# A change to a kernel

A Trainium2 kernel in Tile. Each change is traced through the code before it is run; then its result is given, and at the end why.

## The inputs

From the reference program:

~~~python
kernel_name = 'mk_cond_seq_d4_seqx_r4_7ec04a'
~~~

The reference program's inputs, by name, type and shape:

~~~text
x: float32 [4, 512, 256]
condB_gatescore: float32 [4]
itok_B_0_15: int32 [4]
itok_B_0_7: int32 [4]
itok_B_34_63: int32 [4]
fside_Bx16xSxS_0: float32 [4, 16, 512, 512]
mask_Bx1xSxS_bk0: bool [4, 1, 512, 512]
L0_cond_Wq: float32 [256, 256]
L0_cond_bq: float32 [256]
L0_cond_Wk: float32 [256, 256]
L0_cond_bk: float32 [256]
L0_cond_Wv: float32 [256, 256]
L0_cond_bv: float32 [256]
L0_cond_Wo: float32 [256, 256]
L0_cond_bo: float32 [256]
L0_cond_W1: float32 [256, 1024]
L0_cond_b1: float32 [1024]
L0_cond_W2: float32 [1024, 256]
L0_cond_b2: float32 [256]
L0_cond_gamma1: float32 [256]
L0_cond_beta1: float32 [256]
L0_cond_gamma2: float32 [256]
L0_cond_beta2: float32 [256]
L1_cond_down_W: float32 [64, 256]
L1_cond_down_b: float32 [64]
L1_cond_up_W: float32 [256, 64]
L1_cond_up_b: float32 [256]
L1_cond_expert_W: float32 [16, 64, 64]
L1_cond_expert_b: float32 [16, 64]
L1_cond_domain_emb: float32 [16, 64]
L1_cond_ln_gamma: float32 [256]
L1_cond_ln_beta: float32 [256]
L2_cond_Wi: float32 [8, 256, 1024]
L2_cond_bi: float32 [8, 1024]
L2_cond_Wo: float32 [8, 1024, 256]
L2_cond_bo: float32 [8, 256]
L2_cond_gamma: float32 [8, 256]
L2_cond_beta: float32 [8, 256]
L3_cond_W_ada: float32 [256, 512]
L3_cond_b_ada: float32 [512]
L3_cond_Wq: float32 [256, 256]
L3_cond_bq: float32 [256]
L3_cond_Wk: float32 [256, 256]
L3_cond_bk: float32 [256]
L3_cond_Wv: float32 [256, 256]
L3_cond_bv: float32 [256]
L3_cond_Wo: float32 [256, 256]
L3_cond_bo: float32 [256]
L3_cond_W1: float32 [256, 1024]
L3_cond_b1: float32 [1024]
L3_cond_W2: float32 [1024, 256]
L3_cond_b2: float32 [256]
L3_cond_g2: float32 [256]
L3_cond_beta2: float32 [256]
~~~

## The kernel

This version passes the check below.

~~~python
import math
from contextlib import ExitStack
import numpy as np
import concourse.bass as bass
import concourse.tile as tile
from concourse import mybir
from concourse.masks import make_identity
from concourse._compat import with_exitstack
F32 = mybir.dt.float32
F32R = mybir.dt.float32r
BF16 = mybir.dt.bfloat16
I32 = mybir.dt.int32
U8 = mybir.dt.uint8
AF = mybir.ActivationFunctionType
ALU = mybir.AluOpType
AX = mybir.AxisListType
B, T, D, H, DH, FF = 4, 512, 256, 16, 16, 1024
P = 128
NT = T // P
KT = D // P
FC = FF // P
A = 64
NEG = -1.0e30
LOOK, LAG = 3, 2
CLAG = 22
BURST = 4
MARKS = []
@with_exitstack
def kernel_body(ctx, tc, I, out):
    nc = tc.nc
    sb = ctx.enter_context(tc.tile_pool(name="sb", bufs=1))
    psp = ctx.enter_context(tc.tile_pool(name="psp", bufs=1, space=bass.MemoryType.PSUM))
    drp = ctx.enter_context(tc.tile_pool(name="drp", bufs=1, space=bass.MemoryType.DRAM))
    cnt = [0]
    MARKS.clear()
    def mark(l):
        MARKS.append((nc.get_next_instruction_name(), l))
    def uid(s):
        cnt[0] += 1
        return f"{s}_{cnt[0]}"
    def st(shape, dt, tag, bufs=1):
        return sb.tile(shape, dt, tag=tag, name=uid(tag), bufs=bufs)
    def pt(shape, tag, bufs):
        return psp.tile(shape, F32, tag=tag, name=uid(tag), bufs=bufs)
    def mm_bank():
        return pt([P, 512], "mm", 2)
    ident = st([P, P], F32, "ident")
    make_identity(nc, ident)
    negid = st([P, P], BF16, "negid")
    nc.scalar.mul(negid, ident, NEG)
    identb = st([P, P], BF16, "identb")
    nc.vector.tensor_copy(identb, ident)
    one1 = st([1, 1], F32, "one1")
    nc.gpsimd.memset(one1, 1.0)
    mhalf = st([P, NT], F32, "mhalf")
    nc.gpsimd.memset(mhalf, -0.5)
    cmask = st([P, T], BF16, "cmask")
    nc.gpsimd.memset(cmask, 0.0)
    nc.gpsimd.affine_select(
        cmask[:, T - P :], cmask[:, T - P :], [[-1, P]], ALU.is_ge, NEG, base=0, channel_multiplier=1
    )
    def col_load(src, n, tag):
        t = st([P, n], F32, tag)
        nc.sync.dma_start(t, src.rearrange("(n p) -> p n", p=P))
        return t
    def row_bcast(src, n, tag, bufs=1):
        t = st([P, n], F32, tag, bufs)
        nc.sync.dma_start(t, src.partition_broadcast(P))
        return t
    def split(hi, lo, src):
        nc.vector.tensor_copy(hi, src)
        nc.vector.tensor_tensor(lo, src, hi.bitcast(F32), ALU.subtract)
    def dh(ap):
        return ap.rearrange("p (h d) -> p d h", d=DH)
    def mm3(o, l, r, start, stop):
        nc.tensor.matmul(o, l[0], r[0], start=start, stop=False)
        nc.tensor.matmul(o, l[0], r[1], start=False, stop=False)
        nc.tensor.matmul(o, l[1], r[0], start=False, stop=stop)
    def sl(pair, *idx):
        return tuple(t[idx] for t in pair)
    def load_w(src, k, n, tag, gamma=None, scale=None, hook=None, perm=False):
        raw = st([P, 1024], F32, "wst", 1)
        rv = raw[:, : k * n].rearrange("p (k n) -> p k n", n=n)
        nc.sync.dma_start(rv, src)
        if hook is not None:
            hook(rv)
        if gamma is not None:
            for kk in range(k):
                nc.vector.tensor_scalar(
                    rv[:, kk], rv[:, kk], gamma[:, kk : kk + 1], 1.0 if scale is None else scale, ALU.mult, ALU.mult
                )
        elif scale is not None:
            nc.vector.tensor_scalar(rv, rv, scale, None, ALU.mult)
        hi = st([P, k, n], F32R, tag + "h")
        lo = st([P, k, n], F32R, tag + "l")
        if perm:
            for kk in range(k):
                split(*(t[:, kk].rearrange("p (d h) -> p d h", d=DH) for t in (hi, lo)), dh(rv[:, kk]))
        else:
            split(hi, lo, rv)
        return hi, lo
    def fold_cols(rv, beta, bias_row, tag, scale, perm):
        br = st([1, 2, D], F32, "g", 2)
        nc.sync.dma_start(br[:, 0], bias_row.rearrange("(o n) -> o n", o=1))
        r = br[:, 1]
        rp = r.rearrange("p (d h) -> p d h", d=DH) if perm else r
        bp = dh(br[:, 0]) if perm else br[:, 0]
        if beta is not None:
            ps = mm_bank()
            for kk in range(KT):
                nc.tensor.matmul(ps[:1, :D], beta[:, kk : kk + 1], rv[:, kk], start=kk == 0, stop=kk == KT - 1)
            nc.vector.tensor_tensor(rp, dh(ps[:1, :D]) if perm else ps[:1, :D], bp, ALU.add)
        else:
            nc.vector.tensor_copy(rp, bp)
        ps = mm_bank()
        for f in range(KT):
            nc.tensor.matmul(ps[:, f : f + 1], r[:, f * P : (f + 1) * P], one1, start=True, stop=True)
        o = st([P, KT], F32, tag)
        nc.vector.tensor_scalar(o, ps[:, :KT], scale, None, ALU.mult)
        return o
    def fold_row(rv, k, beta, bias_b, tag):
        ps = mm_bank()
        for kk in range(k):
            nc.tensor.matmul(
                ps[:, :D], beta[:, kk : kk + 1].to_broadcast([P, P]), rv[:, kk, :], start=kk == 0, stop=kk == k - 1
            )
        o = st([P, D], F32, tag)
        nc.vector.tensor_tensor(o, ps[:, :D], bias_b, ALU.add)
        return o
    def spill(b):
        xs = drp.tile([T, D], F32, tag="xs", name=uid("xs"), bufs=4)
        nc.sync.dma_start(xs.rearrange("(i p) d -> p i d", p=P), X[b])
        X[b] = xs
    def fetch(b):
        x = st([P, NT, D], F32, "X", 2)
        nc.sync.dma_start(x, X[b].rearrange("(i p) d -> p i d", p=P))
        X[b] = x
    def ln_stats(x, eps):
        s6 = st([P, NT, 6], F32, "s6", 2)
        mv = st([P, NT, 2], F32, "mv", 3)
        for i in range(NT):
            nc.vector.bn_stats(s6[:, i], x[:, i])
            nc.vector.bn_aggr(mv[:, i], s6[:, i])
        ve = st([P, NT], F32, "ve", 2)
        nc.vector.tensor_scalar(ve, mv[:, :, 1], eps, None, ALU.add)
        rs = st([P, NT], F32, "rs", 3)
        nc.gpsimd.tensor_tensor(rs, ve, mhalf, ALU.pow)
        return mv, rs
    def ln_plain(x, eps, h=None):
        mv, rs = ln_stats(x, eps)
        if h is None:
            h = st([P, NT, D], F32, "act", 3)
        for i in range(NT):
            nc.gpsimd.tensor_scalar(h[:, i], x[:, i], mv[:, i, 0:1], rs[:, i : i + 1], ALU.subtract, ALU.mult)
        return h
    def ln_affine(h, x, eps, gam, bet):
        mv, rs = ln_stats(x, eps)
        for i in range(NT):
            nc.vector.scalar_tensor_tensor(h[:, i], x[:, i], mv[:, i, 0:1], gam, ALU.subtract, ALU.mult)
            nc.vector.scalar_tensor_tensor(h[:, i], h[:, i], rs[:, i : i + 1], bet, ALU.mult, ALU.add)
    def trans_split(h, r):
        hi = st([P, KT, T], F32R, "hTh", 2)
        lo = st([P, KT, T], F32R, "hTl", 2)
        for k in range(KT):
            ps = mm_bank()
            for i in range(NT):
                nc.tensor.transpose(ps[:, i * P : (i + 1) * P], h[:, i, k * P : (k + 1) * P], ident)
            nc.scalar.copy(hi[:, k], ps)
            nc.vector.tensor_tensor(lo[:, k], ps, hi[:, k].bitcast(F32), ALU.subtract)
            yield 0.43, False
        r.append((hi, lo))
    vaug = []
    for j in range(2):
        v = st([P, NT, 18, 17], F32, f"vaug{j}")
        nc.gpsimd.memset(v, 0.0)
        nc.gpsimd.memset(v[:, :, 0:16, 16:17], 1.0)
        vaug.append(v)
    vcount = [0]
    def qkv(hT, W, res):
        scr = []
        for n, (w, bcol) in enumerate(((W["q"], W["bq"]), (W["k"], W["bk"]))):
            s = drp.tile([3, D, T], BF16, tag=f"scr{n}", name=uid("scr"), bufs=2)
            for f in range(KT):
                ps = mm_bank()
                for k in range(KT):
                    mm3(ps, sl(w, slice(None), k, slice(f * P, (f + 1) * P)), sl(hT, slice(None), k), k == 0, k == KT - 1)
                hml = st([P, 3, T], BF16, "qk", 2)
                r1 = st([P, T], F32, "g", 2)
                nc.scalar.activation(hml[:, 0], ps, AF.Identity, bias=bcol[:, f : f + 1])
                nc.vector.scalar_tensor_tensor(r1, ps, bcol[:, f : f + 1], hml[:, 0], ALU.add, ALU.subtract)
                nc.gpsimd.tensor_scalar(hml[:, 1], r1, 1.0, None, ALU.mult)
                nc.vector.tensor_tensor(hml[:, 2], r1, hml[:, 1], ALU.subtract)
                nc.sync.dma_start(s[:, f * P : (f + 1) * P, :].rearrange("c p t -> p c t"), hml)
                yield 1.28, False
            scr.append(s)
        va = vaug[vcount[0] % 2]
        vcount[0] += 1
        for i in range(NT):
            ps = mm_bank()
            for k in range(KT):
                mm3(ps[:, :D], sl(hT, slice(None), k, slice(i * P, (i + 1) * P)), sl(W["v"], slice(None), k), k == 0, k == KT - 1)
            nc.scalar.copy(va[:, i, 0:16, 0:16], ps[:, :D].rearrange("p (h d) -> p h d", d=DH))
            yield 0.64, False
        res.append((scr[0], scr[1], va))
    kstk = []
    for j in range(3):
        k_ = st([99, 4, T], BF16, f"kst{j}")
        nc.gpsimd.memset(k_[96:99], 1.0)
        kstk.append(k_)
    kcount = [0]
    def load_stack(qs, ks, g):
        qst = st([99, 4, T], BF16, "qst", 3)
        kst = kstk[kcount[0] % 3]
        kcount[0] += 1
        qv, kv = (z.rearrange("c (d h) t -> (c d) h t", h=H)[:, 4 * g : 4 * g + 4] for z in (qs, ks))
        for r0, n in ((0, 48), (48, 32), (80, 16)):
            nc.sync.dma_start(kst[r0 : r0 + n], kv[:n])
        for r0, c in ((0, 0), (16, 0), (32, 0), (48, 1), (64, 1), (80, 2)):
            nc.sync.dma_start(qst[r0 : r0 + 16], qv[16 * c : 16 * c + 16])
        return qst, kst
    class Attention:
        look = LOOK
        def __init__(self, b, qkva):
            self.b = b
            self.qkva = qkva
            self.nf = self.nb = 0
            self.late = []
            self.stk, self.PT = {}, {}
            self.av = None
        def begin(self):
            self.qs, self.ks, va = self.qkva[self.b]
            self.vf = va.rearrange("p i h e -> p i (h e)")
            self.ctxt = st([P, NT, D], F32, "ctx", 2)
        def ready(self):
            return self.b in self.qkva
        def front(self):
            if self.nf == 0:
                self.begin()
            n = self.nf
            self.nf += 1
            mark(f"{self.name}.{self.b}")
            if n % 16 == 0:
                self.stk[n // 16] = load_stack(self.qs, self.ks, n // 16)
            self.fill(n // 16, n % 16 // 4, n % 4)
        def can_front(self, look):
            return self.nf < 64 and self.nf - self.nb < look and self.ready()
        def back(self):
            mark(f"{self.name}.{self.b}")
            n = self.nb
            self.nb += 1
            self.late = [(k - 1, f) for k, f in self.late]
            for k, f in self.late:
                if k == 0:
                    f()
            self.late = [(k, f) for k, f in self.late if k > 0]
            if n < 64:
                self.weigh(n // 16, n % 16 // 4, n % 4)
            m = n - LAG
            if 0 <= m < 64 and m % 4 == 3:
                g, i = m // 16, m % 16 // 4
                if i == 0:
                    self.av = pt([P, 512], "av", 1)
                self.gather(g, i)
                if i == NT - 1:
                    avs = st([P, T], F32, "g", 2)
                    nc.scalar.copy(avs, self.av)
                    self.late.append((2, lambda: self.normalise(avs, g)))
        def done(self):
            return self.nb >= 64 + LAG and not self.late
        def normalise(self, avs, g):
            ps = pt([P, 512], "pt", 2)
            for i in range(NT):
                nc.tensor.transpose(ps[:, i * P : (i + 1) * P], avs[:, i * P : (i + 1) * P], ident)
            pv = ps.rearrange("p (i h e) -> p i h e", i=NT, h=4)
            rc = st([P, NT, 4, 1], F32, "rc", 2)
            nc.vector.reciprocal(rc, pv[:, :, :, 16:17])
            nc.vector.tensor_tensor(
                self.ctxt[:, :, 64 * g : 64 * g + 64].rearrange("p i (h d) -> p i h d", d=DH),
                pv[:, :, :, 0:16],
                rc.to_broadcast([P, NT, 4, DH]),
                ALU.mult,
            )
    class Causal(Attention):
        name = "att0"
        look = CLAG
        def fill(self, g, i, hh):
            if (i, hh) == (0, 0):
                self.mx = st([P, NT, 4], F32, "mx4", 2)
            qst, kst = self.stk[g]
            w = (i + 1) * P
            ps = pt([P, 512], "s", 2)
            nc.tensor.matmul(ps[:, :w], qst[:96, hh, i * P : w], kst[:96, hh, :w], start=True, stop=True)
            nc.vector.tensor_tensor_reduce(
                ps[:, :w], ps[:, :w], cmask[:, T - w :], -1.0, 3.0e38, ALU.add, ALU.min,
                accum_out=self.mx[:, i, hh : hh + 1],
            )
            if (i, hh) == (NT - 1, 3):
                m3 = st([P, NT, 4, 3], BF16, "m3", 2)
                r = st([P, NT, 4], F32, "mr", 2)
                nc.vector.tensor_copy(m3[:, :, :, 0], self.mx)
                nc.vector.tensor_tensor(r, self.mx, m3[:, :, :, 0], ALU.subtract)
                nc.vector.tensor_copy(m3[:, :, :, 1], r)
                nc.vector.tensor_tensor(m3[:, :, :, 2], r, m3[:, :, :, 1], ALU.subtract)
                self.m3 = m3
        def peaks(self, g, hh):
            ps = pt([P, 512], "pt", 2)
            for i in range(NT):
                nc.tensor.matmul(
                    ps[96:99, i * P : (i + 1) * P], self.m3[:, i, hh], identb, start=True, stop=True,
                    tile_position=(0, 96),
                )
            nc.scalar.copy(self.stk[g][0][96:99, hh], ps[96:99])
        def front(self):
            super().front()
            n = self.nf - 1
            if n >= 16 and 2 <= n % 16 < 6:
                self.peaks(n // 16 - 1, n % 16 - 2)
            if n == 63:
                self.late += [(k + 2, lambda k=k: self.peaks(3, k)) for k in range(4)]
        def weigh(self, g, c, hh):
            qst, kst = self.stk[g]
            w = T - c * P
            if hh % 2 == 0:
                self.PT[(g, c, hh // 2)] = st([P, 2, T], F32, "PT", 3)
            PT = self.PT[(g, c, hh // 2)]
            ps = pt([P, 512], "pt", 2)
            nc.tensor.matmul(ps[:, :w], kst[:, hh, c * P : (c + 1) * P], qst[:, hh, c * P :], start=True, stop=True)
            nc.scalar.activation(PT[:, hh % 2, :w], ps[:, :w], AF.Exp)
            if hh % 2 == 1:
                nc.gpsimd.affine_select(
                    PT[:, :, :P], PT[:, :, :P], [[0, 2], [1, P]], ALU.is_ge, 0.0, base=0, channel_multiplier=-1
                )
        def gather(self, g, c):
            for hh in range(4):
                h = 4 * g + hh
                nc.tensor.matmul(
                    self.av[32 * hh : 32 * hh + 32, c * P :],
                    self.vf[:, c, 17 * h : 17 * h + 32],
                    self.PT[(g, c, hh // 2)][:, hh % 2, : T - c * P],
                    start=c == 0, stop=c == NT - 1, tile_position=(0, 32 * hh), skip_group_check=True,
                )
    class Biased(Attention):
        name = "att3"
        def begin(self):
            super().begin()
            b = self.b
            m8 = st([P, NT, T // 4], I32, "qk", 2)
            nc.sync.dma_start(m8, I["mask_Bx1xSxS_bk0"][b, 0].rearrange("(i p) k -> p i k", p=P))
            self.mk = st([P, NT, T], BF16, "mk", 1)
            nc.vector.tensor_copy(
                self.mk.rearrange("p i k -> p (i k)"), m8.rearrange("p i k -> p (i k)").bitcast(U8)
            )
            self.sc = {}
            self.nload = 0
        def load(self):
            n = self.nload
            self.nload += 2
            if n >= 64:
                return
            g, i, hh = n // 16, n % 16 // 4, n % 4
            t = st([P, 2, T], F32, "stage", 5)
            h0 = 4 * g + hh
            nc.sync.dma_start(
                t, I["fside_Bx16xSxS_0"][self.b, h0 : h0 + 2, i * P : (i + 1) * P, :].rearrange("h q k -> q h k")
            )
            self.sc[n], self.sc[n + 1] = t[:, 0], t[:, 1]
        def fill(self, g, i, hh):
            n = 16 * g + 4 * i + hh
            while self.nload <= n:
                self.load()
            qst, kst = self.stk[g]
            sc = self.sc[n]
            ps = pt([P, 512], "s", 2)
            nc.tensor.matmul(ps, negid, self.mk[:, i], start=True, stop=False)
            nc.tensor.matmul(ps, qst[:96, hh, i * P : (i + 1) * P], kst[:96, hh], start=False, stop=True)
            mx = st([P, 1], F32, "mx", 5)
            nc.vector.tensor_tensor_reduce(sc, ps, sc, -1.0, 3.0e38, ALU.add, ALU.min, accum_out=mx)
            nc.gpsimd.tensor_scalar(sc, sc, -1.0, mx, ALU.mult, ALU.add)
        def weigh(self, g, i, hh):
            sc = self.sc.pop(16 * g + 4 * i + hh)
            if hh % 2 == 0:
                self.PT[(g, i, hh // 2)] = st([P, 2, T], F32, "PT", 3)
            PT = self.PT[(g, i, hh // 2)]
            pp = pt([P, 512], "pt", 2)
            for c in range(NT):
                nc.tensor.transpose(pp[:, c * P : (c + 1) * P], sc[:, c * P : (c + 1) * P], ident)
            nc.scalar.activation(PT[:, hh % 2], pp, AF.Exp)
        def gather(self, g, i):
            for c in range(NT):
                for hh in range(4):
                    h = 4 * g + hh
                    nc.tensor.matmul(
                        self.av[32 * hh : 32 * hh + 32, i * P : (i + 1) * P],
                        self.vf[:, c, 17 * h : 17 * h + 32],
                        self.PT[(g, i, hh // 2)][:, hh % 2, c * P : (c + 1) * P],
                        start=c == 0, stop=c == NT - 1, tile_position=(0, 32 * hh),
                    )
    def proj_tok(lT, w, i, k_list):
        ps = mm_bank()
        n = len(k_list)
        for x, k in enumerate(k_list):
            mm3(ps[:, :D], sl(lT, slice(None), k, slice(i * P, (i + 1) * P)), sl(w, slice(None), k), x == 0, x == n - 1)
        return ps[:, :D]
    def ffn(hT, w1, w2, b1, kind, finish):
        def up(half, cc):
            tk = slice(half * 256, half * 256 + 256)
            ps = mm_bank().rearrange("p (u t) -> p u t", u=2)
            for u in range(2):
                c = 2 * cc + u
                cs = slice((c % 4) * P, (c % 4 + 1) * P)
                for k in range(KT):
                    mm3(ps[:, u], sl(w1[c // 4], slice(None), k, cs), sl(hT, slice(None), k, tk), k == 0, k == KT - 1)
            g = st([P, 2, 256], F32, "g", 2)
            gh = st([P, 2, 256], F32R, "gh", 2)
            gl = st([P, 2, 256], F32R, "gl", 2)
            hb = g if kind == "gelu" else st([P, 2, 256], F32, "hb", 1)
            for u in range(2):
                c = 2 * cc + u
                if kind == "gelu":
                    nc.scalar.activation(g[:, u], ps[:, u], AF.Gelu, bias=b1[:, c : c + 1])
                else:
                    nc.scalar.activation(g[:, u], ps[:, u], AF.Tanh, bias=b1[1][:, c : c + 1], scale=0.851)
                    nc.scalar.activation(hb[:, u], ps[:, u], AF.Identity, bias=b1[0][:, c : c + 1])
            if kind != "gelu":
                nc.vector.scalar_tensor_tensor(g, g, 1.0, hb, ALU.add, ALU.mult)
            nc.scalar.copy(gh, g)
            nc.vector.tensor_tensor(gl, g, gh.bitcast(F32), ALU.subtract)
            return gh, gl
        def down(acc, cc, gh, gl):
            for u in range(2):
                c = 2 * cc + u
                wh, wl = w2[c // 4][0][:, c % 4], w2[c // 4][1][:, c % 4]
                for i in range(2):
                    o = acc[:, i]
                    ts_ = slice(i * P, (i + 1) * P)
                    beg, end = c == 0 and i == 0, c == FC - 1
                    nc.tensor.matmul(o, gh[:, u, ts_], wh, start=beg, stop=False, skip_group_check=True)
                    nc.tensor.matmul(o, gh[:, u, ts_], wl, start=False, stop=False, skip_group_check=True)
                    nc.tensor.matmul(o, gl[:, u, ts_], wh, start=False, stop=end, skip_group_check=True)
        for half in range(2):
            acc = None
            last = None
            for cc in range(FC // 2):
                new = up(half, cc)
                yield 1.28, True
                if acc is None:
                    acc = pt([P, 2, D], "acc", 1)
                else:
                    down(acc, cc - 1, *last)
                    yield 1.28, cc < FC // 2 - 1
                last = new
            down(acc, FC // 2 - 1, *last)
            for i in range(2):
                finish(2 * half + i, acc[:, i])
            yield 1.28, False
    w2d = lambda a, k: a.rearrange("(k p) n -> p k n", p=P)
    W0 = {}
    def prep_attn(pre, Wd, gamma, beta):
        bo = row_bcast(I[f"{pre}_bo"], D, "z")
        r = {}
        for c, sc in (("q", 0.25), ("k", None), ("v", None)):
            def hook(rv):
                r["b"] = fold_cols(rv, beta, I[f"{pre}_b{c}"], f"A_fb{c}", sc or 1.0, c != "v")
            Wd[c] = load_w(w2d(I[f"{pre}_W{c}"], KT), KT, D, f"A_W{c}", gamma, sc, hook, c != "v")
            Wd["b" + c] = r["b"]
        bvf = r["b"]
        def hooko(rv):
            r["o"] = fold_row(rv, KT, bvf, bo, "A_fbo")
        Wd["o"] = load_w(w2d(I[f"{pre}_Wo"], KT), KT, D, "A_Wo", None, None, hooko)
        Wd["bo"] = r["o"]
    def load_ffn(src1, src2, gamma, hook=None, scale2=None):
        w1, w2 = [], []
        for n in range(2):
            raw = st([P, 1024], F32, "wst", 1)
            rv = raw.rearrange("p (k n) -> p k n", n=FF // 2)
            nc.sync.dma_start(rv, src1[:, :, n * 512 : n * 512 + 512])
            if hook is not None:
                hook(rv, n)
            if gamma is not None:
                for k in range(KT):
                    nc.vector.tensor_scalar(rv[:, k], rv[:, k], gamma[:, k : k + 1], None, ALU.mult)
            w1.append((st([P, KT, FF // 2], F32R, "F1h", 2), st([P, KT, FF // 2], F32R, "F1l", 2)))
            split(*w1[-1], rv)
            raw = st([P, 1024], F32, "wst", 1)
            r2 = raw.rearrange("p (k n) -> p k n", n=D)
            nc.sync.dma_start(r2, src2[:, 4 * n : 4 * n + 4])
            if scale2 is not None:
                nc.vector.tensor_scalar(r2, r2, scale2, None, ALU.mult)
            w2.append((st([P, FC // 2, D], F32R, "F2h", 2), st([P, FC // 2, D], F32R, "F2l", 2)))
            split(*w2[-1], r2)
        return w1, w2
    def prep_ffn(pre, Wd, gamma, beta, sig):
        b1 = col_load(I[f"{pre}_b1"], FC, "F_b1")
        def hook(rv, n):
            ps = mm_bank()
            for f in range(4):
                for kk in range(KT):
                    nc.tensor.matmul(
                        ps[:, f : f + 1], rv[:, kk, f * P : (f + 1) * P], beta[:, kk : kk + 1],
                        start=kk == 0, stop=kk == KT - 1,
                    )
            nc.vector.tensor_tensor(b1[:, 4 * n : 4 * n + 4], ps[:, :4], b1[:, 4 * n : 4 * n + 4], ALU.add)
        Wd["w1"], Wd["w2"] = load_ffn(
            w2d(I[f"{pre}_W1"], KT), w2d(I[f"{pre}_W2"], FC), gamma, hook, 0.5 if sig else None
        )
        if sig:
            b17 = st([P, FC], F32, "F_b17")
            nc.vector.tensor_scalar(b17, b1, 0.851, None, ALU.mult)
            Wd["b1"] = (b1, b17)
        else:
            Wd["b1"] = b1
        Wd["b2"] = row_bcast(I[f"{pre}_b2"], D, "F_b2")
    X, XA, Q0, Q3 = {}, {}, {}, {}
    gate = row_bcast(I["condB_gatescore"], B, "gate")
    def l0_pre(b):
        x = st([P, NT, D], F32, "act", 3)
        nc.sync.dma_start(x, I["x"][b].rearrange("(i p) d -> p i d", p=P))
        ln_plain(x, 1e-5, x)
        r = []
        yield from trans_split(x, r)
        yield from qkv(r[0], W0, r)
        Q0[b] = r[1]
    def l0_post(b):
        x = st([P, NT, D], F32, "X", 2)
        nc.sync.dma_start(x, I["x"][b].rearrange("(i p) d -> p i d", p=P))
        X[b] = x
        r = []
        yield from trans_split(att0[b].ctxt, r)
        x1 = st([P, NT, D], F32, "act", 3)
        for i in range(NT):
            nc.gpsimd.tensor_tensor(x1[:, i], x[:, i], W0["bo"], ALU.add)
            ps = proj_tok(r[0], W0["o"], i, range(KT))
            nc.vector.tensor_tensor(x1[:, i], ps, x1[:, i], ALU.add)
            yield 0.64, False
        XA[b] = x1
    def l0_ffn(b):
        x, x1 = X[b], XA[b]
        r = []
        yield from trans_split(ln_plain(x1, 1e-5), r)
        for i in range(NT):
            nc.gpsimd.tensor_tensor(x1[:, i], x1[:, i], x[:, i], ALU.subtract)
            nc.gpsimd.tensor_tensor(x1[:, i], x1[:, i], W0["b2"], ALU.add)
        def finish(i, acc):
            nc.vector.tensor_tensor(x1[:, i], acc, x1[:, i], ALU.add)
            nc.vector.scalar_tensor_tensor(x[:, i], x1[:, i], gate[:, b : b + 1], x[:, i], ALU.mult, ALU.add)
        yield from ffn(r[0], W0["w1"], W0["w2"], W0["b1"], "gelu", finish)
        spill(b)
    W1 = {}
    def prep_l1():
        raw = st([P, 1024], F32, "wst", 1)
        dw = raw[:A, :D]
        nc.sync.dma_start(dw, I["L1_cond_down_W"])
        ps = mm_bank()
        for k in range(KT):
            nc.tensor.transpose(ps[:, k * A : (k + 1) * A], dw[:, k * P : (k + 1) * P], ident[:A, :A])
        dwt = st([P, KT, A], F32, "g", 2)
        nc.scalar.copy(dwt, ps[:, : KT * A].rearrange("p (k a) -> p k a", a=A))
        W1["down"] = (st([P, KT, A], F32R, "dwh"), st([P, KT, A], F32R, "dwl"))
        split(*W1["down"], dwt)
        raw = st([P, 1024], F32, "wst", 1)
        uw = raw[:, : KT * A].rearrange("p (k a) -> p k a", a=A)
        nc.sync.dma_start(uw, I["L1_cond_up_W"].rearrange("(k p) a -> p k a", p=P))
        ps = mm_bank()
        for k in range(KT):
            nc.tensor.transpose(ps[:A, k * P : (k + 1) * P], uw[:, k], ident)
        uwt = st([A, D], F32, "g", 2)
        nc.scalar.copy(uwt, ps[:A, :D])
        W1["up"] = (st([A, D], F32R, "uwh"), st([A, D], F32R, "uwl"))
        split(*W1["up"], uwt)
        db = st([A, 1], F32, "db")
        nc.sync.dma_start(db, I["L1_cond_down_b"].rearrange("(a o) -> a o", o=1))
        W1["db"] = db
        W1["ub"] = row_bcast(I["L1_cond_up_b"], D, "ub")
        W1["g"] = row_bcast(I["L1_cond_ln_gamma"], D, "l1g")
        W1["be"] = row_bcast(I["L1_cond_ln_beta"], D, "l1b")
        ids = st([A, B], I32, "ids")
        nc.sync.dma_start(ids, I["itok_B_0_15"].partition_broadcast(A))
        idf = st([A, B], F32, "idf")
        nc.vector.tensor_copy(idf, ids)
        ge = st([A, B], F32, "ge")
        nc.vector.tensor_scalar(ge, idf, 0.0, None, ALU.is_ge)
        val = st([A, B], F32, "val")
        nc.vector.tensor_scalar(val, idf, 15.0, None, ALU.is_le)
        nc.vector.tensor_tensor(val, val, ge, ALU.mult)
        inv = st([A, B], F32, "inv")
        nc.vector.tensor_scalar(inv, val, -1.0, 1.0, ALU.mult, ALU.add)
        idc = st([1, B], I32, "idc")
        nc.vector.tensor_scalar(idc, ids[0:1], 0, 15, ALU.max, ALU.min)
        W1["ex"] = []
        for b in range(B):
            rv = nc.sync.value_load(idc[0:1, b : b + 1], min_val=0, max_val=15)
            ew = st([A, A], F32, "ew", 1)
            nc.sync.dma_start(ew, I["L1_cond_expert_W"][bass.ds(rv, 1)].rearrange("e o a -> (e o) a"))
            eb = st([A, 2], F32, "eb", 1)
            nc.sync.dma_start(eb[:, 0:1], I["L1_cond_expert_b"][bass.ds(rv, 1)].rearrange("e a -> a e"))
            nc.sync.dma_start(eb[:, 1:2], I["L1_cond_domain_emb"][bass.ds(rv, 1)].rearrange("e a -> a e"))
            ps = mm_bank()
            nc.tensor.transpose(ps[:A, :A], ew, ident[:A, :A])
            we = st([A, A], F32, "we", 1)
            nc.vector.tensor_scalar(we, ident[:A, :A], inv[:, b : b + 1], None, ALU.mult)
            nc.vector.scalar_tensor_tensor(we, ps[:A, :A], val[:, b : b + 1], we, ALU.mult, ALU.add)
            pair = (st([A, A], F32R, f"weh{b}"), st([A, A], F32R, f"wel{b}"))
            split(*pair, we)
            bb = st([A, 1], F32, f"ebb{b}")
            nc.vector.scalar_tensor_tensor(bb, eb[:, 0:1], val[:, b : b + 1], eb[:, 1:2], ALU.mult, ALU.add)
            W1["ex"].append((pair, bb))
    def l1(b):
        fetch(b)
        x = X[b]
        r = []
        yield from trans_split(x, r)
        xT = r[0]
        ps = mm_bank()
        for k in range(KT):
            mm3(ps[:A], sl(W1["down"], slice(None), k), sl(xT, slice(None), k), k == 0, k == KT - 1)
        g = st([P, T], F32, "g", 2)
        nc.scalar.activation(g[:A], ps[:A], AF.Gelu, bias=W1["db"])
        gh = st([P, T], F32R, "gh", 2)
        gl = st([P, T], F32R, "gl", 2)
        nc.scalar.copy(gh[:A], g[:A])
        nc.vector.tensor_tensor(gl[:A], g[:A], gh[:A].bitcast(F32), ALU.subtract)
        yield 1.28, False
        pair, bb = W1["ex"][b]
        ps = mm_bank()
        mm3(ps[:A], pair, (gh[:A], gl[:A]), True, True)
        gh2 = st([P, T], F32R, "gh", 2)
        gl2 = st([P, T], F32R, "gl", 2)
        nc.scalar.activation(gh2[:A], ps[:A], AF.Identity, bias=bb)
        nc.vector.scalar_tensor_tensor(gl2[:A], ps[:A], bb, gh2[:A].bitcast(F32), ALU.add, ALU.subtract)
        xr = st([P, NT, D], F32, "act", 3)
        for i in range(NT):
            nc.gpsimd.tensor_tensor(xr[:, i], x[:, i], W1["ub"], ALU.add)
        yield 0.64, False
        for i in range(NT):
            ps = mm_bank()
            ts_ = slice(i * P, (i + 1) * P)
            mm3(ps[:, :D], (gh2[:A, ts_], gl2[:A, ts_]), W1["up"], True, True)
            nc.vector.tensor_tensor(xr[:, i], ps[:, :D], xr[:, i], ALU.add)
            yield 0.32, False
        ln_affine(x, xr, 1e-5, W1["g"], W1["be"])
        spill(b)
    W2 = {}
    def prep_l2_idx():
        ids = st([1, B], I32, "ids2")
        nc.sync.dma_start(ids, I["itok_B_0_7"].rearrange("(o b) -> o b", o=1))
        nc.vector.tensor_scalar(ids, ids, 0, 7, ALU.max, ALU.min)
        W2["ids"] = ids
    def l2_weights(b):
        rv = nc.sync.value_load(W2["ids"][0:1, b : b + 1], min_val=0, max_val=7)
        dsl = bass.ds(rv, 1)
        w1, w2 = load_ffn(
            I["L2_cond_Wi"][dsl].rearrange("e (k p) n -> p (e k) n", p=P),
            I["L2_cond_Wo"][dsl].rearrange("e (k p) n -> p (e k) n", p=P),
            None,
        )
        b1 = st([P, FC], F32, "E_b1", 2)
        nc.sync.dma_start(b1, I["L2_cond_bi"][dsl].rearrange("e (n p) -> p (e n)", p=P))
        rows = st([P, 3, D], F32, "E_rows", 1)
        for n, nm in enumerate(("bo", "gamma", "beta")):
            nc.sync.dma_start(rows[:, n], I[f"L2_cond_{nm}"][dsl].rearrange("e d -> (e d)").partition_broadcast(P))
        W2[b] = w1, w2, b1, rows
    def l2(b):
        w1, w2, b1, rows = W2[b]
        fetch(b)
        x = X[b]
        r = []
        yield from trans_split(x, r)
        xr = st([P, NT, D], F32, "act", 3)
        for i in range(NT):
            nc.gpsimd.tensor_tensor(xr[:, i], x[:, i], rows[:, 0], ALU.add)
        def finish(i, acc):
            nc.vector.tensor_tensor(xr[:, i], acc, xr[:, i], ALU.add)
        yield from ffn(r[0], w1, w2, b1, "gelu", finish)
        ln_affine(x, xr, 1e-12, rows[:, 1], rows[:, 2])
    W3 = {}
    half = D // 2
    freqs = np.exp(np.arange(half, dtype=np.float32) * np.float32(-math.log(10000.0) / (half - 1))).astype(np.float32)
    def prep_ada():
        fr = st([P, 1], F32, "fr")
        io = st([P, 1], F32, "io")
        nc.sync.dma_start(fr, I["freqs"].rearrange("(p o) -> p o", o=1))
        ids = st([P, B], I32, "ids3")
        nc.sync.dma_start(ids, I["itok_B_34_63"].partition_broadcast(P))
        tf = st([P, B], F32, "tf")
        nc.vector.tensor_copy(tf, ids)
        q0 = st([P, B], F32, "q0")
        qh = st([P, B], BF16, "q0h")
        ql = st([P, B], F32, "q0l")
        nc.vector.tensor_scalar(q0, tf, 0.01, None, ALU.mult)
        nc.vector.tensor_copy(qh, q0)
        nc.vector.tensor_tensor(ql, q0, qh, ALU.subtract)
        nc.vector.scalar_tensor_tensor(tf, qh, -100.0, tf, ALU.mult, ALU.add)
        nc.vector.scalar_tensor_tensor(tf, ql, -100.0, tf, ALU.mult, ALU.add)
        nc.vector.scalar_tensor_tensor(tf, tf, 0.01, q0, ALU.mult, ALU.add)
        nc.vector.tensor_scalar(tf, tf, 4000.0, None, ALU.mult)
        e = st([P, B], F32, "e3")
        nc.vector.tensor_scalar(e, tf, fr, None, ALU.mult)
        s = st([P, 2, B], F32, "s3")
        ni = st([P, B], I32, "ni")
        nf = st([P, B], F32, "nf")
        y = st([P, B], F32, "y3")
        C1 = 6.28125
        C2 = float(np.float32(2 * math.pi - C1))
        C3 = float(2 * math.pi - C1 - float(np.float32(2 * math.pi - C1)))
        for n in range(2):
            nc.vector.tensor_scalar(y, e, 1.0 / (2 * math.pi), 0.25 * n, ALU.mult, ALU.add)
            nc.vector.tensor_copy(ni, y)
            nc.vector.tensor_copy(nf, ni)
            nc.vector.scalar_tensor_tensor(y, nf, -C1, e, ALU.mult, ALU.add)
            nc.vector.scalar_tensor_tensor(y, nf, -C2, y, ALU.mult, ALU.add)
            nc.vector.scalar_tensor_tensor(y, nf, -C3, y, ALU.mult, ALU.add)
            if n:
                nc.vector.tensor_scalar(y, y, math.pi / 2, None, ALU.add)
            nc.vector.tensor_scalar(nf, y, math.pi, -2 * math.pi, ALU.is_gt, ALU.mult)
            nc.vector.tensor_tensor(y, y, nf, ALU.add)
            nc.vector.tensor_scalar(nf, y, -math.pi, 2 * math.pi, ALU.is_lt, ALU.mult)
            nc.vector.tensor_tensor(y, y, nf, ALU.add)
            nc.vector.tensor_scalar(y, y, 3.14159, -3.14159, ALU.min, ALU.max)
            nc.scalar.activation(s[:, n], y, AF.Sin)
        th = st([P, 2, B], F32, "th3")
        nc.scalar.activation(th, s, AF.Tanh, scale=0.5)
        nc.vector.tensor_scalar(th, th, 0.5, 0.5, ALU.mult, ALU.add)
        nc.vector.tensor_tensor(s, s, th, ALU.mult)
        W3["emb"] = s
    def ada(b):
        raw = st([P, 1024], F32, "wst", 1)
        wa = raw[:, : KT * 2 * D].rearrange("p (k n) -> p k n", n=2 * D)
        nc.sync.dma_start(wa, w2d(I["L3_cond_W_ada"], KT))
        bb = st([P, 2 * D], F32, "g", 2)
        nc.sync.dma_start(bb, I["L3_cond_b_ada"].partition_broadcast(P))
        ps = mm_bank()
        for k in range(KT):
            nc.tensor.matmul(ps, W3["emb"][:, k, b : b + 1].to_broadcast([P, P]), wa[:, k], start=k == 0, stop=k == KT - 1)
        ss = st([P, 2, D], F32, "z", 1)
        nc.vector.tensor_tensor(ss.rearrange("p n d -> p (n d)"), ps, bb, ALU.add)
        nc.vector.tensor_scalar(ss[:, 0], ss[:, 0], 1.0, None, ALU.add)
        return ss
    def l3_pre(b):
        ss = ada(b)
        x = X[b]
        ln_affine(x, x, 1e-5, ss[:, 0], ss[:, 1])
        r = []
        yield from trans_split(x, r)
        yield from qkv(r[0], W3, r)
        spill(b)
        Q3[b] = r[1]
    def l3_post(b):
        fetch(b)
        x = X[b]
        r = []
        yield from trans_split(att3[b].ctxt, r)
        for i in range(NT):
            nc.gpsimd.tensor_tensor(x[:, i], x[:, i], W3["bo"], ALU.add)
            ps = proj_tok(r[0], W3["o"], i, range(KT))
            nc.vector.tensor_tensor(x[:, i], ps, x[:, i], ALU.add)
            yield 0.64, False
        spill(b)
    def l3_ffn(b):
        fetch(b)
        x = X[b]
        r = []
        yield from trans_split(ln_plain(x, 1e-5), r)
        for i in range(NT):
            nc.gpsimd.tensor_tensor(x[:, i], x[:, i], W3["b2"], ALU.add)
        def finish(i, acc):
            nc.vector.tensor_tensor(x[:, i], acc, x[:, i], ALU.add)
            nc.sync.dma_start(out[b, i * P : (i + 1) * P, :], x[:, i])
        yield from ffn(r[0], W3["w1"], W3["w2"], W3["b1"], "tanh", finish)
    def call(f, *a):
        f(*a)
        return
        yield
    def chain(*gens):
        for label, g in gens:
            mark(label)
            for y in g:
                yield y
                mark(label)
    def mix(a, b):
        live = [a, b]
        while live:
            for g in list(live):
                while True:
                    try:
                        y = next(g)
                    except StopIteration:
                        live.remove(g)
                        break
                    yield y
                    if not y[1]:
                        break
    def run(att, nxt, dense, total):
        spent = 0.0
        def ahead(extra=0):
            if att is None:
                if nxt is not None and nxt.can_front(nxt.look + extra):
                    nxt.front()
            elif att.can_front(att.look + extra):
                att.front()
            elif att.nf >= 64 and nxt is not None:
                held = 4 - att.nb // 16 + (nxt.nf + 15) // 16
                left = 64 - att.nb if nxt.look > 8 else 0
                if (nxt.nf % 16 or held < 3) and nxt.can_front(nxt.look + extra - left):
                    nxt.front()
        def step():
            nonlocal dense, spent
            while dense is not None:
                try:
                    cost, more = next(dense)
                except StopIteration:
                    dense = None
                    return
                spent += cost
                ahead(more and BURST)
                if not more:
                    return
        while att is not None and not att.done():
            ahead()
            if att.nb < 64 and att.nf - att.nb < min(att.look, 64 - att.nb):
                continue
            att.back()
            while dense is not None and spent < total * att.nb / 64:
                step()
        while dense is not None:
            step()
    cols = {k: col_load(I[k], KT, k) for k in (
        "L0_cond_gamma1", "L0_cond_beta1", "L0_cond_gamma2", "L0_cond_beta2", "L3_cond_g2", "L3_cond_beta2")}
    att0 = [Causal(b, Q0) for b in range(B)]
    att3 = [Biased(b, Q3) for b in range(B)]
    prep_attn("L0_cond", W0, cols["L0_cond_gamma1"], cols["L0_cond_beta1"])
    run(None, None, chain(("pre0.0", l0_pre(0))), 0)
    def rest():
        prep_ffn("L0_cond", W0, cols["L0_cond_gamma2"], cols["L0_cond_beta2"], False)
        yield 1.0, False
        prep_ada()
        prep_l1()
        prep_l2_idx()
        yield 1.0, False
    run(att0[0], att0[1], chain(("pre0.1", l0_pre(1)), ("prep", rest())), 12)
    for b in range(1, 3):
        run(att0[b], att0[b + 1], chain(
            (f"pre0.{b + 1}", l0_pre(b + 1)), (f"post0.{b - 1}", l0_post(b - 1)), (f"ffn0.{b - 1}", l0_ffn(b - 1))), 33)
    run(att0[3], None, chain(("post0.2", l0_post(2)), ("ffn0.2", l0_ffn(2)),
                             ("prep", call(prep_attn, "L3_cond", W3, None, None))), 25)
    run(None, None, mix(chain(("post0.3", l0_post(3)), ("ffn0.3", l0_ffn(3)), ("prep", call(l2_weights, 0))),
                        chain(("l1.0", l1(0)), ("l1.1", l1(1)))), 0)
    run(None, att3[0], mix(chain(("l2.0", l2(0)), ("pre3.0", l3_pre(0)), ("prep", call(l2_weights, 1))),
                           chain(("l1.2", l1(2)), ("l1.3", l1(3)))), 0)
    run(att3[0], att3[1], chain(("l2.1", l2(1)), ("prep", call(l2_weights, 2)), ("pre3.1", l3_pre(1))), 31)
    run(att3[1], att3[2], chain(("l2.2", l2(2)), ("prep", call(l2_weights, 3)), ("pre3.2", l3_pre(2)),
                                ("post3.0", l3_post(0))), 34)
    run(att3[2], att3[3], chain(
        ("l2.3", l2(3)), ("prep", call(prep_ffn, "L3_cond", W3, cols["L3_cond_g2"], cols["L3_cond_beta2"], True)),
        ("pre3.3", l3_pre(3)), ("post3.1", l3_post(1))), 34)
    run(att3[3], None, chain(("post3.2", l3_post(2)), ("ffn3.0", l3_ffn(0)), ("ffn3.1", l3_ffn(1)),
                             ("ffn3.2", l3_ffn(2))), 66)
    run(None, None, chain(("post3.3", l3_post(3)), ("ffn3.3", l3_ffn(3))), 0)
_INS = [
    "x", "condB_gatescore", "itok_B_0_15", "itok_B_0_7", "itok_B_34_63", "fside_Bx16xSxS_0", "mask_Bx1xSxS_bk0",
    *[f"L0_cond_{n}" for n in ("Wq", "bq", "Wk", "bk", "Wv", "bv", "Wo", "bo", "W1", "b1", "W2", "b2",
                               "gamma1", "beta1", "gamma2", "beta2")],
    *[f"L1_cond_{n}" for n in ("down_W", "down_b", "up_W", "up_b", "expert_W", "expert_b", "domain_emb",
                               "ln_gamma", "ln_beta")],
    *[f"L2_cond_{n}" for n in ("Wi", "bi", "Wo", "bo", "gamma", "beta")],
    *[f"L3_cond_{n}" for n in ("W_ada", "b_ada", "Wq", "bq", "Wk", "bk", "Wv", "bv", "Wo", "bo", "W1", "b1",
                               "W2", "b2", "g2", "beta2")],
]
def kernel(**inputs):
    import concourse.bacc as bacc
    from concourse.bass_utils import run_bass_kernel_spmd
    nc = bacc.Bacc("TRN2", target_bir_lowering=False, num_devices=1)
    half = D // 2
    arrays = {n: np.ascontiguousarray(inputs[n]) for n in _INS}
    arrays["mask_Bx1xSxS_bk0"] = arrays["mask_Bx1xSxS_bk0"].view(np.int32)
    arrays["freqs"] = np.exp(
        np.arange(half, dtype=np.float32) * np.float32(-math.log(10000.0) / (half - 1))
    ).astype(np.float32)
    I = {}
    feed = {}
    for n, a in arrays.items():
        feed[f"in_{n}_dram"] = a
        I[n] = nc.dram_tensor(f"in_{n}_dram", a.shape, mybir.dt.from_np(a.dtype), kind="ExternalInput").ap()
    out = nc.dram_tensor("out_0_dram", (B, T, D), F32, kind="ExternalOutput").ap()
    with tile.TileContext(nc, schedule_with_timeline_sim=True) as tc:
        kernel_body(tc, I, out)
    r = run_bass_kernel_spmd(nc, [feed], core_ids=[0])
    return r.results[0]["out_0_dram"]
~~~

## The check

Each version is built for the chip and then run in the instruction-level simulator with its race detector on. The run must end, and the outputs must be finite and agree with the reference within bounds. A version can fail by a data race, a semaphore race, a deadlock, NaN or inf, wrong values, a read of memory that it has not written, or a refusal by the build. The simulator fills memory that was never written with NaN and refuses most reads of bytes that still belong to an earlier tile. Tile gives a tile its slot at its first write; tiles of one tag take their slots in the order in which the code first writes them, while other ready work may be reordered; a deadlock over slots is found when the kernel is built.

## Change 1, to the kernel above

~~~diff
--- before.py
+++ after.py
@@ -323,9 +323,15 @@
             if hh % 2 == 0:
                 self.PT[(g, c, hh // 2)] = st([P, 2, T], F32, "PT", 3)
             PT = self.PT[(g, c, hh // 2)]
-            ps = pt([P, 512], "pt", 2)
-            nc.tensor.matmul(ps[:, :w], kst[:, hh, c * P : (c + 1) * P], qst[:, hh, c * P :], start=True, stop=True)
-            nc.scalar.activation(PT[:, hh % 2, :w], ps[:, :w], AF.Exp)
+            pair = w <= T // 2
+            if not pair or hh % 2 == 0:
+                self.ps = pt([P, 512], "pt", 2)
+            o = self.ps[:, w * (hh % 2) : w * (hh % 2) + w] if pair else self.ps[:, :w]
+            nc.tensor.matmul(o, kst[:, hh, c * P : (c + 1) * P], qst[:, hh, c * P :], start=True, stop=True)
+            if not pair:
+                nc.scalar.activation(PT[:, hh % 2, :w], o, AF.Exp)
+            elif hh % 2 == 1:
+                nc.scalar.activation(PT[:, :, :w], self.ps[:, : 2 * w].rearrange("p (u t) -> p u t", u=2), AF.Exp)
             if hh % 2 == 1:
                 nc.gpsimd.affine_select(
                     PT[:, :, :P], PT[:, :, :P], [[0, 2], [1, P]], ALU.is_ge, 0.0, base=0, channel_multiplier=-1
@@ -489,6 +495,10 @@
             w2.append((st([P, FC // 2, D], F32R, "F2h", 2), st([P, FC // 2, D], F32R, "F2l", 2)))
             split(*w2[-1], r2)
         return w1, w2
+    def reload_ffn():
+        W0["w1"], W0["w2"] = load_ffn(
+            w2d(I["L0_cond_W1"], KT), w2d(I["L0_cond_W2"], FC), cols["L0_cond_gamma2"]
+        )
     def prep_ffn(pre, Wd, gamma, beta, sig):
         b1 = col_load(I[f"{pre}_b1"], FC, "F_b1")
         def hook(rv, n):
@@ -837,16 +847,15 @@
         prep_l2_idx()
         yield 1.0, False
     run(att0[0], att0[1], chain(("pre0.1", l0_pre(1)), ("prep", rest())), 12)
-    for b in range(1, 3):
-        run(att0[b], att0[b + 1], chain(
-            (f"pre0.{b + 1}", l0_pre(b + 1)), (f"post0.{b - 1}", l0_post(b - 1)), (f"ffn0.{b - 1}", l0_ffn(b - 1))), 33)
-    run(att0[3], None, chain(("post0.2", l0_post(2)), ("ffn0.2", l0_ffn(2)),
-                             ("prep", call(prep_attn, "L3_cond", W3, None, None))), 25)
-    run(None, None, mix(chain(("post0.3", l0_post(3)), ("ffn0.3", l0_ffn(3)), ("prep", call(l2_weights, 0))),
-                        chain(("l1.0", l1(0)), ("l1.1", l1(1)))), 0)
-    run(None, att3[0], mix(chain(("l2.0", l2(0)), ("pre3.0", l3_pre(0)), ("prep", call(l2_weights, 1))),
-                           chain(("l1.2", l1(2)), ("l1.3", l1(3)))), 0)
-    run(att3[0], att3[1], chain(("l2.1", l2(1)), ("prep", call(l2_weights, 2)), ("pre3.1", l3_pre(1))), 31)
+    run(att0[1], att0[2], chain(("pre0.2", l0_pre(2)), ("post0.0", l0_post(0)), ("ffn0.0", l0_ffn(0))), 33)
+    run(att0[2], att0[3], chain(("pre0.3", l0_pre(3)), ("post0.1", l0_post(1)), ("ffn0.1", l0_ffn(1)),
+                                ("l1.0", l1(0))), 38)
+    run(att0[3], att3[0], chain(("post0.2", l0_post(2)), ("ffn0.2", l0_ffn(2)), ("prep", call(l2_weights, 0)),
+                                ("prep", call(prep_attn, "L3_cond", W3, None, None)), ("l2.0", l2(0)),
+                                ("l1.1", l1(1)), ("pre3.0", l3_pre(0))), 70)
+    run(att3[0], att3[1], chain(("prep", call(reload_ffn)), ("post0.3", l0_post(3)), ("ffn0.3", l0_ffn(3)),
+                                ("prep", call(l2_weights, 1)), ("l1.2", l1(2)), ("l2.1", l2(1)), ("l1.3", l1(3)),
+                                ("prep", call(l2_weights, 2)), ("pre3.1", l3_pre(1))), 70)
     run(att3[1], att3[2], chain(("l2.2", l2(2)), ("prep", call(l2_weights, 3)), ("pre3.2", l3_pre(2)),
                                 ("post3.0", l3_post(0))), 34)
     run(att3[2], att3[3], chain(
~~~

### Trace

1. The hunks in order.
 - `Causal.weigh`: for w ≤ 256 (c = 2, 3) two heads share one "pt" PSUM tile, kept in `self.ps`, and one Exp fills `PT[:, :, :w]`.
 - `reload_ffn`: new; `load_ffn` again into tags "wst", F1h/F1l, F2h/F2l, rebinding `W0["w1"]` and `W0["w2"]`.
 - Schedule: l1.0 moves into the att0[2] run. The att0[3] run becomes post0.2, ffn0.2, l2_weights(0), prep_attn L3, l2.0, l1.1, pre3.0, with att3[0] as successor. The att3[0] run begins with reload_ffn, post0.3 and ffn0.3. Tags touched: "wst" (1), "z" (1), A_W* (1), A_fbo (1), "X" (2), hTh/hTl (2), "mm" (2), "act" (3).

2. `weigh` widths. c = 0 gives w = 512 and c = 1 gives 384: unpaired, one bank each, as before. c = 2 gives w = 256: hh = 0 writes columns 0:256 and hh = 1 writes 256:512, 2 KiB in total. c = 3 gives columns 0:128 and 128:256. The Exp input `self.ps[:, : 2 * w]` viewed as (2, w) matches `PT[:, :, :w]`. For the odd head `self.ps` is the tile set at the even head, since n advances hh by one per `back`.

3. Does the second `start=True` in one bank harm the first head? The Trainium skill's PSUM page says the first matmul's flag clears the written bits of the bank and not its data. Each product is a single matmul with nothing added later, so columns 0:w stay intact. The subsequent affine_select runs at hh odd, after the Exp in code, with both halves written.

4. Could the held "pt" tile starve the others? Between heads 0 and 1 of a pair, `peaks` may take "pt" tiles. Two slots exist; one is held, and each of the others is written and read out within its own helper. The hold ends with the odd head's matmul and Exp, which need no further "pt" slot. This gives no cycle.

5. `reload_ffn` values. The original load applied `gamma` to W1 and passed scale2 None for "gelu"; the reload passes `cols["L0_cond_gamma2"]` and no scale2, the same. The hook's effect lies in `W0["b1"]`, tag F_b1, rewritten only by the later L3 prep_ffn. `l0_ffn(3)` reads `W0["w1"]` when its generator runs, after the reload, so it gets the new tiles. The names `cols` and `load_ffn` exist by then.

6. Data order in the moved phases. l1.0 runs after ffn0.0, whose `spill(0)` sets `X[0]`; W1 came from `prep_l1` in the att0[0] run. l2.0 follows l1.0 and l2_weights(0); pre3.0 follows l2.0 and prep_attn L3. l1.2 precedes l2_weights(2), l1.3 follows ffn0.3. Every read has its writer earlier in code.

7. Now prep_attn L3 against post0.3. `l0_post(3)` reads `W0["bo"]` (A_fbo, one slot) and `W0["o"]` (A_Woh and A_Wol, one slot each). prep_attn L3 writes new tiles of those tags earlier in code. A slot is released only after all accessors of the old tile, so the new `split(hi, lo, rv)` into A_Woh must wait for post0.3's `proj_tok(r[0], W0["o"], ...)`. In the old order post0.3 also came after prep_attn, and the wait could be met: no phase that waits for the blocked tail of prep_attn came between them. The question is what now lies between.

8. What the blocked tail holds. The L3 Wo load sits in `raw = st([P, 1024], F32, "wst", 1)`. Its readers are `fold_row`'s matmuls and the split. The split cannot write until post0.3 has read `W0["o"]`, so the only "wst" slot stays occupied. `fold_row`'s result o (A_fbo) likewise waits for post0.3's gpsimd adds with `W0["bo"]`, and holds its "mm" bank and the "z" tile bo meanwhile.

9. Next user of "wst" in code: l2.0 and l1.1 use none. pre3.0 calls `ss = ada(b)`, which starts `raw = st([P, 1024], F32, "wst", 1)` and DMAs W_ada. That DMA waits for the slot of step 8. ada's `ss` also needs "z". Thus `ln_affine(x, x, 1e-5, ss[:, 0], ss[:, 1])` waits for post0.3.

10. Does post0.3 wait for pre3.0? `trans_split` in pre3.0 first-writes a tile of hTh with `nc.scalar.copy(hi[:, k], ps)`, from transposes of the x that ln_affine has not produced. post0.3's `trans_split(att0[b].ctxt, r)` first-writes the next hTh and "mm" tiles. Tiles of one tag are first written in code order, so post0.3's hTh may not precede pre3.0's, whatever slots are free. post0.3's `proj_tok` reads that hTh.

11. Is the trace order truly pre3.0 before post0.3? `run(att0[3], att3[0], ...)` ends with `while dense is not None: step()`, so pre3.0 is fully written out before the att3[0] run starts. The chain there opens with reload_ffn, then post0.3. No interleaving reverses it.

12. The cycle closes: post0.3's projection → its hTh and "mm" tiles → pre3.0's hTh and "mm" tiles → ln_affine → ada's W_ada in "wst" → release of L3 Wo's raw → split into A_Woh → release of `W0["o"]` → post0.3's projection. Reordering cannot cut it, since each link is a data dependence, a single slot or the first-write order of one tag. The old order had l2_weights(0), the next "wst" user, after ffn0.3, and pre3.0 later still, which is why it ran.

13. Other candidates. For F1h, l2_weights(0) displaces W0's weights after ffn0.2, their last reader now that the reload serves ffn0.3; no cycle there. "X" has two slots: l2.0's tile is stuck until pre3.0 spills, while l1.1's spills and frees one for post0.3, so that tag alone does not block.

14. Weighing: the paired Exp and the reload look right in value. The slot cycle is certain on every schedule and is met while the kernel is built, before any simulated value. The forecast is a deadlock over slots.

Verdict before the run: it deadlocks (chance of passing: 4 in 100).

### Result

The version deadlocked.

~~~text
DeadlockException: Deadlock detected!
Tile stage_1402_6553 (needed by I-6554, InstDMACopy from kernel.py::369) is waiting for a slot of tag 'stage' of pool 'sb' (bufs=5); all of that tag's slots are held by stage_1313_6162, stage_1321_6188, stage_1360_6347, stage_1378_6428, stage_1393_6503.
Tile F_b1_2422_11830 (needed by I-11831, InstDMACopy from kernel.py::64) is waiting for a slot of tag 'F_b1' of pool 'sb' (bufs=1); all of that tag's slots are held by F_b1_263_1146.
Tile F_b2_2438_11884 (needed by I-11885, InstDMACopy from kernel.py::68) is waiting for a slot of tag 'F_b2' of pool 'sb' (bufs=1); all of that tag's slots are held by F_b2_278_1196.
Tile wst_1262_5933 (needed by I-5934, InstDMACopy from kernel.py::738) is waiting for a slot of tag 'wst' of pool 'sb' (bufs=1); all of that tag's slots are held by wst_1127_5217.
Tile A_Woh_1130_5224 (needed by I-5226, InstTensorCopy from kernel.py::71) is waiting for a slot of tag 'A_Woh' of pool 'sb' (bufs=1); all of that tag's slots are held by A_Woh_44_177.
Tile av_1306_6129 (needed by I-6130, InstMatmult from kernel.py::342) is waiting for a slot of tag 'av' of pool 'psp' (bufs=1); all of that tag's slots are held by av_1216_5706.
Tile X_1511_7167 (needed by I-7168, InstDMACopy from kernel.py::136) is waiting for a slot of tag 'X' of pool 'sb' (bufs=2); all of that tag's slots are held by X_1132_5229, X_1349_6292.
If the tiles on a line above must be live at the same time, raise bufs= for their tag or give some of them another tag.
  line 893, in kernel: with tile.TileContext(nc, schedule_with_timeline_sim=True) as tc:
~~~

## Trying a fix

Steps 7 to 12 found it: A_Woh_1130_5224 waits for A_Woh_44_177, Wo's raw wst_1127_5217 stays held, and ada's wst_1262_5933 waits. Moving `l0_post(3)` behind pre3.0 set it off. The output half of L3's preparation must follow post0.3; q, k and v stay.

~~~diff
--- before.py
+++ after.py
@@ -463,5 +463,4 @@
     W0 = {}
     def prep_attn(pre, Wd, gamma, beta):
-        bo = row_bcast(I[f"{pre}_bo"], D, "z")
         r = {}
         for c, sc in (("q", 0.25), ("k", None), ("v", None)):
@@ -470,9 +469,9 @@
             Wd[c] = load_w(w2d(I[f"{pre}_W{c}"], KT), KT, D, f"A_W{c}", gamma, sc, hook, c != "v")
             Wd["b" + c] = r["b"]
-        bvf = r["b"]
+    def prep_out(pre, Wd):
+        bo = row_bcast(I[f"{pre}_bo"], D, "z")
         def hooko(rv):
-            r["o"] = fold_row(rv, KT, bvf, bo, "A_fbo")
+            Wd["bo"] = fold_row(rv, KT, Wd["bv"], bo, "A_fbo")
         Wd["o"] = load_w(w2d(I[f"{pre}_Wo"], KT), KT, D, "A_Wo", None, None, hooko)
-        Wd["bo"] = r["o"]
     def load_ffn(src1, src2, gamma, hook=None, scale2=None):
         w1, w2 = [], []
@@ -839,4 +838,5 @@
     att3 = [Biased(b, Q3) for b in range(B)]
     prep_attn("L0_cond", W0, cols["L0_cond_gamma1"], cols["L0_cond_beta1"])
+    prep_out("L0_cond", W0)
     run(None, None, chain(("pre0.0", l0_pre(0))), 0)
     def rest():
@@ -854,5 +854,6 @@
                                 ("prep", call(prep_attn, "L3_cond", W3, None, None)), ("l2.0", l2(0)),
                                 ("l1.1", l1(1)), ("pre3.0", l3_pre(0))), 70)
-    run(att3[0], att3[1], chain(("prep", call(reload_ffn)), ("post0.3", l0_post(3)), ("ffn0.3", l0_ffn(3)),
+    run(att3[0], att3[1], chain(("prep", call(reload_ffn)), ("post0.3", l0_post(3)),
+                                ("prep", call(prep_out, "L3_cond", W3)), ("ffn0.3", l0_ffn(3)),
                                 ("prep", call(l2_weights, 1)), ("l1.2", l1(2)), ("l2.1", l2(1)), ("l1.3", l1(3)),
                                 ("prep", call(l2_weights, 2)), ("pre3.1", l3_pre(1))), 70)
~~~

L3's Wo and its folded bias are now written after post0.3 has read W0's, so "wst" and "z" are free for ada and the cycle is cut. `W3["o"]` is first read in post3.0, one run later, and A_fbv keeps the v bias until then. No tag grows. Two F1h slots and two X slots suffice in the new order. A hidden fault in the paired Exp or the early att3 fronts remains possible; a pass is much likelier. Chance of passing: 87 in 100.

The patched version passed the check.

The run confirms that the slot cycle is gone in the simulator's check; the patched version was not run on a chip. The patch cures the fault: L3's Wo is now loaded after the last read of `W0["o"]`. It gives up preparing Wo and its bias during the att0[3] run. "must follow post0.3" is too strong as a rule: separate tags for L3's Wo and bias would also break the wait, if SBUF had room for their 5,120 bytes a partition, which is more than pool `sb` leaves free here.

## Why change 1 failed

The rule comes from the check's text: a slot is given at first write, tiles of one tag are first written in code order, and a slot cycle stops the build. Before the change, post0.3 was the dense phase next written out after `prep_attn` for L3, ahead of pre3.0 and of the next user of "wst", so the old Wo could be read and released.

On a chip. The build stops while the instructions are being ordered, so no program exists and nothing reaches a chip.

The trace in hindsight. The forecast was right, by the true cause. Steps 7 to 9 decided it, and the message lists the waits for A_Woh and "wst" that they predict. It lists none for A_fbo or "z": the gpsimd adds that end step 8's second wait read x and `W0["bo"]` but no projection, so that wait is no part of the cycle. Steps 10 to 12 closed the cycle through the hTh and "mm" order, which the check's text supports but the message does not list. The trace did not foresee the "av" line: line 342 is the matmul of `Causal.gather`, so `att0[3].ctxt`, which post0.3's `trans_split` reads, was unfinished, and that too keeps post0.3's projection from finishing. Step 13's reading of "X" fits the message: the held X_1132_5229 is likely l2.0's tile and X_1349_6292 likely post0.3's. Doubts on the paired Exp and the reload are settled, for the check, by the patched version, which keeps both.

To carry over. When a load into tags with no spare slot is moved relative to other phases, find the last reader of the old tile; if it is written later than another user of the load's staging tag, trace whether that reader waits, by data or first-write order, for that user.
